# A change to a kernel

A Trainium2 kernel in raw Bass. Each change is traced through the code before it is run; then its result is given, and at the end why.

## The inputs

From the reference program:

~~~python
kernel_name = 'mk_sandwich_d1_jaxref_r4_9dda8c'
~~~

The reference program's inputs, by name, type and shape:

~~~text
L0_attn_x: float32 [1, 4096, 256]
L0_attn_ln1_g: float32 [256]
L0_attn_ln1_b: float32 [256]
L0_attn_ln2_g: float32 [256]
L0_attn_ln2_b: float32 [256]
L0_attn_att_mix_k: float32 [1, 1, 256]
L0_attn_att_mix_v: float32 [1, 1, 256]
L0_attn_att_mix_r: float32 [1, 1, 256]
L0_attn_time_decay: float32 [256]
L0_attn_time_first: float32 [256]
L0_attn_Wk: float32 [256, 256]
L0_attn_Wv: float32 [256, 256]
L0_attn_Wr: float32 [256, 256]
L0_attn_Wo: float32 [256, 256]
L0_attn_ffn_mix_k: float32 [1, 1, 256]
L0_attn_ffn_mix_r: float32 [1, 1, 256]
L0_attn_Wk_ffn: float32 [1024, 256]
L0_attn_Wr_ffn: float32 [256, 256]
L0_attn_Wv_ffn: float32 [256, 1024]
L0_ffn_w1s: float32 [256, 1024]
L0_ffn_w2s: float32 [256, 1024]
L0_ffn_w3s: float32 [1024, 256]
L0_ffn_W1: float32 [8, 256, 1024]
L0_ffn_W2: float32 [8, 256, 1024]
L0_ffn_W3: float32 [8, 1024, 256]
L0_ffn_Wg: float32 [256, 8]
~~~

## The kernel

This version passes the check below. Parts that the changes do not touch are left out, as marked.

~~~python
from contextlib import ExitStack
import concourse.bass as bass
from concourse import mybir
F32 = mybir.dt.float32
F16 = mybir.dt.float16
I32 = mybir.dt.int32
U32 = mybir.dt.uint32
ALU = mybir.AluOpType
ACT = mybir.ActivationFunctionType
AX = mybir.AxisListType
P = 128
T = 4096
C = 256
CT = C // P
F = 1024
FT = F // P
E = 8
CH = 256
TT = CH // P
NC = T // CH
NS = (T + E * (P - 1)) // P
# ... lines 22 to 28 stand in the diff
HS = 64.0
PIECE = CT * F
# ... lines 31 to 33 left out
def wait(eng, sem, value):
    if not isinstance(value, int) or value > 0:
        eng.wait_ge(sem, value)
def build(nc, a):
    ctx = ExitStack()
    with ctx:
        def sb(name, shape, dt=F32):
            return ctx.enter_context(nc.sbuf_tensor(name, [P] + list(shape), dt))
# ... lines 42 to 44 left out
        def S(name):
            if name not in sems:
                sems[name] = ctx.enter_context(nc.semaphore(name))
# ... lines 48 to 54 stand in the diff
        arena = sb("arena", [16 * PIECE], F16)
        raw = [arena[:, b * 2 * PIECE:(b + 1) * 2 * PIECE].bitcast(F32) for b in range(3)]
# ... lines 57 to 63 left out
        neg_decay = sb("neg_decay", [CT, CH])
# ... lines 65 to 75 left out
        chan = [CT, CH]
        x_in = sb("x_in", tok)
        x_res = sb("x_res", tok)
        normed = [sb(f"normed{b}", tok) for b in range(2)]
# ... lines 80 to 82 left out
        xn2T = [sb(f"xn2T{b}", [CT, CH + 1]) for b in range(2)]
        delta = sb("delta", chan)
        delta2 = sb("delta2", chan)
        mixed = [sb(f"mixed{m}", chan) for m in range(3)]
        mix_s = [sb(f"mix_s{m}", [2] + chan, F16) for m in range(3)]
        mix2_s = [sb(f"mix2_s{m}", [2] + chan, F16) for m in range(2)]
        val = sb("val", chan)
        er = sb("er", chan)
        state = sb("state", [3, CT, CH + 1])
        top, aa, bb = (state[:, n] for n in range(3))
# ... lines 93 to 103 stand in the diff
        sh_s = sb("sh_s", [2, FT, CH], F16)
        rows = [sb(f"rows{b}", [TT, ROW]) for b in range(2)]
        xf_s = sb("xf_s", [2] + chan, F16)
        gu = [sb(f"gu{b}", [2, CH]) for b in range(GUS)]
# ... lines 108 to 114 left out
        onehot = sb("onehot", [TT, E], F16)
        next_row = sb("next_row", [TT, E])
# ... lines 117 to 122 left out
        hold_pool = sb("hold_pool", [1])
        warm = sb("warm", [1])
# ... lines 125 to 130 stand in the diff
                           for b in (er, val))
# ... lines 132 to 138 stand in the diff
        slot_sum = [normed[1][:, b, :] for b in range(2)]
        slot_out = [normed[0][:, 1, :], normed2[:, 1, :]]
        slot_id = [row_of[b][:, 0:1] for b in range(2)]
        tp = [ps(f"tp{b}", [CT, CH]) for b in range(2)]
        up = [ps(f"up{b}", [2, CH]) for b in range(4)]
        yp = [ps(f"yp{b}", tok) for b in range(2)]
        x_tok = a["x"].rearrange("o (c t p) d -> (o c) p t d", c=NC, p=P)
        out_rows = a["out"].rearrange("o t d -> (o t) d")
        def tiles(w):
            return w.rearrange("(k p) n -> p k n", p=P)
# ... lines 149 to 165 stand in the diff
        def early_piece(i, p, h):
            return [(h - 1, 0 if p == 0 else 2)] if not isinstance(i, int) or 0 <= h - 1 < E else []
        def late_piece(i, p, h):
            return [(h - 1, 1)] if p == 0 and (not isinstance(i, int) or 0 <= h - 1 < E) else []
        def own_in_raw(b, until=N_OWN):
            return OWN_BUFFER[:until].count(b)
        def on(c):
            return not isinstance(c, int) or 0 <= c < NC
        def at_step(i, n):
            return isinstance(i, int) and i == n
# ... lines 176 to 198 left out
        def _(sp):
            def load_own(n):
                src, k, width, _ = pieces[n]
                b = OWN_BUFFER[n]
                if b in OWN_BUFFER[:n]:
                    sp.wait_ge(S("piece_lo"), max(o for o in range(n) if OWN_BUFFER[o] == b) + 1)
                sp.dma_start(own_raw[b][:, 0:k * width].rearrange("p (k n) -> p k n", k=k),
                             src).then_inc(S(f"piece_in{b}"), 16)
            def load_expert(e, m):
                src = tiles(a[("W1", "W2", "W3")[m]][bass.ds(e, 1)].rearrange("e k n -> (e k) n"))
                if isinstance(e, int) and e == 0:
                    sp.wait_ge(S("piece_lo"), max(n for n in range(N_OWN) if OWN_BUFFER[n] == m) + 1)
                wait(sp, S(f"expert_lo{m}"), e)
                sp.dma_start(raw[m].rearrange("p (k n) -> p k n", k=(CT, CT, FT)[m]),
                             src).then_inc(S(f"piece_in{m}"), 16)
            def store_expert(e, m):
# ... lines 215 to 231 stand in the diff
                if on(i - 1):
                    wait(sp, S("x1"), TT * (i - 1))
                    sp.dma_start(x_res[:], x_tok[bass.ds(i - 1, 1)]).then_inc(S("x_res"), 16)
                if on(i + 2):
                    wait(sp, S("normed"), TT * (i + 2))
                    sp.dma_start(x_in[:], x_tok[bass.ds(i + 2, 1)]).then_inc(S("x_in"), 16)
# ... lines 238 to 248 stand in the diff
            return pe.matmul(out, stat(1), mov(0), start=False, stop=last)
        @block.tensor
        def _(pe):
# ... lines 252 to 262 left out
            def token_major(bank, x, w, tiles, done, ready=None):
                for t in range(TT):
                    for k in range(tiles):
                        if ready and t == 0 and k % 2 == 0:
                            ready(k // 2)
                        m = three(pe, bank[:, t, :], lambda s: x[:, s, k, t * P:(t + 1) * P],
                                  lambda s: w(s, k), k == 0, k == tiles - 1)
                m.then_inc(S(done), 1)
            pe.wait_ge(S("ident"), 2)
            def step(i, p, h):
                c0, c1, c2 = i, i - 1, i - 2
                def projection(m):
# ... lines 275 to 278 left out
                    if at_step(i, 0) and m == 0:
                        pe.wait_ge(S("piece_lo"), NEEDS_KVR)
# ... lines 281 to 285 left out
                    elif on(c0 - 1):
                        wait(pe, S(("dist", "val", "er")[m]), c0)
# ... lines 288 to 315 left out
                def ranks():
                    if not on(c2):
                        return
                    if at_step(i, 2):
                        pe.wait_ge(S("triangle"), 3)
                    wait(pe, S("onehot"), TT * (c2 + 1))
                    rank = tp[0][:, 1, 0:TT * E].rearrange("p (t e) -> p t e", t=TT)
                    total = tp[0][:, 1, TT * E:2 * TT * E].rearrange("p (t e) -> p t e", t=TT)
                    for t in range(TT):
                        for before in range(t):
                            pe.matmul(rank[:, t, :], ones[:], onehot[:, before, :], start=(before == 0), stop=False)
                        pe.matmul(rank[:, t, :], below[:], onehot[:, t, :], start=(t == 0), stop=True)
                    for t in range(TT):
                        for s in range(TT):
                            m = pe.matmul(total[:, t, :], ones[:], onehot[:, s, :], start=(s == 0), stop=(s == TT - 1))
                    m.then_inc(S("rank_mm"), 1)
# ... lines 332 to 368 left out
                def receptance():
                    if not on(c1):
                        return
                    if at_step(i, 1):
                        pe.wait_ge(S("piece_lo"), NEEDS_FFN)
# ... lines 374 to 376 left out
                def channel_mix_up(q):
                    if not on(c1):
                        return
                    if at_step(i, 1):
                        pe.wait_ge(S("piece_lo"), NEEDS_FFN)
# ... lines 382 to 384 left out
                    elif q and on(c0):
                        wait(pe, S(("dist", "val", "er")[q - 1]), c0 + 1)
# ... lines 387 to 389 left out
                def channel_mix_down(q):
# ... lines 391 to 394 left out
                    if q == 0:
                        wait(pe, S("y_sh"), c1 - 1)
                    wait(pe, S("kf"), 4 * c1 + q + 1)
                    for f in (2 * q, 2 * q + 1):
                        pe.matmul(yp[1][:, 0, :], kf[:, f, 0:P], w_fv[:, f, :], start=(f == 0), stop=(f == FT - 1))
                    if q == 3:
                        for f in range(FT):
                            m = pe.matmul(yp[1][:, 1, :], kf[:, f, P:CH], w_fv[:, f, :], start=(f == 0),
                                          stop=(f == FT - 1))
                        m.then_inc(S("fv_mm"), 1)
                def output():
# ... lines 406 to 415 stand in the diff
                    if at_step(i, 2):
                        pe.wait_ge(S("piece_lo"), N_OWN)
                    wait(pe, S("x3a"), c1 + 1 if on(c1) else NC)
                    token_major(yp[1], sh_s, lambda s, k: shared_w[:, 2, s, k * C:(k + 1) * C], FT, "sh_dn_mm",
# ... lines 420 to 422 left out
                transpose_xf()
                projection(1)
# ... lines 425 to 435 stand in the diff
                transpose_next()
# ... lines 437 to 483 left out
        def _(act):
            act.dma_start(vec[:, 0:DECAY, :], a["columns"]).then_inc(S("vec_in"), 16)
            def own_hi(n):
# ... lines 487 to 489 left out
                act.activation(dst[:, 0, :], own_raw[b][:, 0:k * width], ACT.Copy,
                               scale=WS).then_inc(S("piece_hi"), 1)
            def expert_hi(e, m):
                wait(act, S(f"piece_in{m}"), 16 * (own_in_raw(m) + e + 1))
                if isinstance(e, int) and e == 0:
                    act.wait_ge(S("piece_lo"), max(n for n in range(N_OWN) if OWN_BUFFER[n] == 3 + m % 2) + 1)
# ... lines 496 to 501 left out
                act.activation(cut[m % 2][:, 0, :], raw[m], ACT.Copy, scale=WS).then_inc(S("expert_hi"), 1)
            def channel_norm(dst, bank, g, b, c, mm, done, mixes, n_mix, halo):
# ... lines 504 to 506 left out
                for k in range(CT):
                    act.activation(dst[:, k, 1:CH + 1], bank[:, k, :], ACT.Identity, bias=vec[:, b, k:k + 1],
                                   scale=vec[:, g, k:k + 1]).then_inc(S(done), 1)
            def normalized(dst, src, n, factor, offset, done):
                for t in range(TT):
                    act.activation(dst[:, t, :], src[:, t, :], ACT.Identity, bias=inv[n][:, offset, t:t + 1],
                                   scale=inv[n][:, factor, t:t + 1]).then_inc(S(done), 1)
# ... lines 514 to 524 left out
            act.activation(vec[:, MINUS_FIRST, :], vec[:, TIME_FIRST, :], ACT.Copy, scale=-1.0).then_inc(S("minus"), 1)
            act.wait_ge(S("decay"), 1)
            act.activation(vec[:, MINUS_DECAY, :], vec[:, DECAY, :], ACT.Copy, scale=-1.0).then_inc(S("minus"), 1)
            act.wait_ge(S("minus"), 2)
            act.wait_ge(S("const"), 5)
            act.wait_ge(S("state0"), 6)
            def step(i, p, h):
# ... lines 532 to 540 stand in the diff
                        wait(act, S("r_mm"), c0 + 1)
                        act.activation(er[:], up[2][:], ACT.Exp, scale=-1 / WS).then_inc(S("er"), 1)
                ABOVE = ((E_KEEP, MINUS_DECAY, -1), (E_DECAY, DECAY, 1), (E_NOW, MINUS_FIRST, -1),
                         (E_OLD, TIME_FIRST, 1))
                def above(pair):
                    if on(c0):
                        wait(act, S("dist"), c0 + 1)
                        wait(act, S("num"), c0)
                        for n, v, sign in ABOVE[2 * pair:2 * pair + 2]:
                            for k in range(CT):
                                act.activation(ex[:, n, k, :], dist[:, k, :], ACT.Relu, bias=vec[:, v, k:k + 1],
                                               scale=sign / WS).then_inc(S("above"), 1)
                def exps(pair):
                    if on(c0):
                        n = 2 * pair
                        wait(act, S("above"), 8 * c0 + 2 * n + 4)
                        act.activation(ex[:, n:n + 2], ex[:, n:n + 2], ACT.Exp, scale=-1.0).then_inc(S("exps"), 1)
# ... lines 558 to 563 left out
                def xf_hi():
                    if on(c2):
                        wait(act, S("t4_mm"), c2 + 1)
                        wait(act, S("sh_up_mm"), PAIRS * c2)
                        act.activation(xf_s[:, 0], tp[0][:], ACT.Copy).then_inc(S("xf_hi"), 1)
                def mix2_hi(m):
                    if on(c1):
# ... lines 571 to 573 left out
                        act.activation(mix2_s[m][:, 0], mixed2[m][:], ACT.Copy).then_inc(S("mix2_hi"), 1)
                def relu_up(q):
                    if on(c1):
# ... lines 577 to 579 left out
                        act.activation(relu_k[q % 2][:], up[(11 + q) % 4][:], ACT.Relu,
                                       scale=1 / WS).then_inc(S("relu"), 1)
# ... lines 582 to 587 left out
                def sigmoid():
                    if on(c1):
                        wait(act, S("r2_mm"), c1 + 1)
                        wait(act, S("x1"), TT * c1)
                        act.activation(gate_r[:], yp[0][:], ACT.Tanh, scale=0.5 / WS).then_inc(S("sig"), 1)
                def gelu(g):
                    if on(c2):
                        wait(act, S("sh_gate_mm"), PAIRS * c2 + g + 1)
                        wait(act, S("sh_lo"), PAIRS * c2 + g + 1 - GUS)
                        act.activation(gu[g % GUS][:], up[(3 + 2 * g) % 4][:], ACT.Gelu,
                                       scale=1 / WS).then_inc(S("gelu"), 1)
                def sh_hi(g):
                    if on(c2):
                        wait(act, S("gu"), PAIRS * c2 + g + 1)
# ... lines 602 to 612 stand in the diff
                        wait(act, S(("k", "v", "r")[m] + "_mm"), i + 1)
                        act.activation(mix_s[m][:, 0], mixed[m][:], ACT.Copy).then_inc(S("mix_hi"), 1)
# ... lines 615 to 619 left out
                def xf():
# ... lines 621 to 636 left out
                def y_shared():
                    if on(c2):
                        wait(act, S("sh_dn_mm"), c2 + 1)
                        wait(act, S(f"scattered{p}"), 16 * TT * (h - 1))
                        act.activation(rows[p][:, :, SHARED:SHARED + C], yp[1][:], ACT.Copy,
                                       scale=1 / (WS * HS)).then_inc(S("y_sh"), 1)
# ... lines 643 to 671 left out
                sh_hi(2)
                late_hi()
# ... lines 674 to 690 stand in the diff
                return bass.ds(act.value_load(slot_row[0:1, bass.ds(n, 1)], min_val=0, max_val=E * REGION - P), P)
            def load_weights(n, b, part, used, value):
# ... lines 693 to 697 left out
                if part == 2:
                    dst, src = expert_w[b][:, 2], w_split[bass.ds(e, 1), :, 2]
                else:
                    def half(w):
                        return w.rearrange("p m h (k n) -> p (m h k) n", k=CT)[:, :, part * F // 2:(part + 1) * F // 2]
                    dst = half(expert_w[b][:, 0:2])
                    src = half(w_split[bass.ds(e, 1), :, 0:2].rearrange("e p m h n -> (e p) m h n"))
# ... lines 705 to 711 stand in the diff
                for part in range(2):
                    load_weights(0, 0, part, "sh_up_mm", PAIRS * NC)
                act.wait_ge(S("scattered_xf"), 16 * TT)
                act.wait_ge(S("scattered0"), 16 * TT * (NC // 2))
# ... lines 716 to 721 stand in the diff
            def slot_step(j, b, h):
                if is_slot(j + 1):
                    wait(act, S("slot_t"), j + 2)
                    act.activation(slot_xs[1 - b][:, 0], tp[1 - b][:, :, 0:P], ACT.Copy).then_inc(S("slot_x_hi"), 1)
                if is_slot(j + 3):
                    load_x(j + 3, 1 - b)
                if is_slot(j):
                    load_weights(j, b, 2, "slot_dn", j - 1)
                    for q in range(2):
                        wait(act, S("slot_up"), 2 * j + q + 1)
                        wait(act, S("slot_h_lo"), 2 * j + q - 1)
                        act.activation(slot_g[q], up[2 * q][:].rearrange("p k n -> p (k n)"), ACT.Gelu,
                                       scale=1 / WS).then_inc(S("slot_gelu"), 1)
# ... lines 735 to 738 left out
                        act.activation(slot_h[b][:, 0, q * FT // 2:(q + 1) * FT // 2, :],
                                       slot_g[q].rearrange("p (f n) -> p f n", n=P),
# ... lines 741 to 749 stand in the diff
            def held(sem, value):
                wait(dve, sem, value)
# ... lines 752 to 755 left out
            dve.memset(eps_ws[:], EPS * WS * WS).then_inc(S("const"), 1)
            dve.memset(ws[:], WS).then_inc(S("const"), 1)
            dve.memset(zero[:], 0.0).then_inc(S("const"), 1)
            def own_lo(n):
                _, k, width, dst = pieces[n]
                dve.wait_ge(S("piece_hi"), n + 1)
                dve.scalar_tensor_tensor(out=dst[:, 1, :], in0=own_raw[OWN_BUFFER[n]][:, 0:k * width],
                                         scalar=WS, in1=dst[:, 0, :], op0=ALU.mult,
                                         op1=ALU.subtract).then_inc(S("piece_lo"), 1)
            def expert_lo(e, m):
                wait(dve, S("expert_hi"), 3 * e + m + 1)
                dve.scalar_tensor_tensor(out=cut[m % 2][:, 1, :], in0=raw[m], scalar=WS, in1=cut[m % 2][:, 0, :],
                                         op0=ALU.mult, op1=ALU.subtract).then_inc(S(f"expert_lo{m}"), 1)
# ... lines 769 to 774 left out
            def ln0_moments(c):
                wait(dve, S("x_in"), 16 * (c + 1))
# ... lines 777 to 808 left out
            def distances(c):
                wait(dve, S("top"), CT * (c + 1))
                dve.tensor_tensor(dist[:], up[0][:], top[:, :, 0:CH], ALU.subtract).then_inc(S("dist"), 1)
            def kept(c):
                wait(dve, S("exps"), 2 * c + 1)
                wait(dve, S("val"), c + 1)
                wait(dve, S("above"), 8 * (c + 1))
                dve.tensor_tensor(dist[:], ex[:, E_KEEP], val[:], ALU.mult).then_inc(S("kept"), 1)
# ... lines 817 to 828 left out
            def den_old(c):
                wait(dve, S("bb"), CT * (c + 1))
                wait(dve, S("exps"), 2 * (c + 1))
                dve.tensor_tensor(den[:], ex[:, E_OLD], bb[:, :, 0:CH], ALU.mult).then_inc(S("denominator"), 1)
            def den_now(c):
                wait(dve, S("denominator"), 4 * c + 1)
                dve.tensor_tensor(den[:], den[:], ex[:, E_NOW], ALU.add).then_inc(S("denominator"), 1)
            def den_r(c):
                wait(dve, S("denominator"), 4 * c + 2)
                wait(dve, S("er"), c + 1)
                dve.scalar_tensor_tensor(out=er[:], in0=er[:], scalar=1.0, in1=den[:], op0=ALU.add,
                                         op1=ALU.mult).then_inc(S("denominator"), 1)
            def divide(c):
                wait(dve, S("denominator"), 4 * c + 3)
                dve.reciprocal(er[:], er[:]).then_inc(S("denominator"), 1)
            def num_old(c):
                wait(dve, S("aa"), CT * (c + 1))
                wait(dve, S("exps"), 2 * (c + 1))
                dve.tensor_tensor(dist[:], ex[:, E_OLD], aa[:, :, 0:CH], ALU.mult).then_inc(S("old"), 1)
            def num(c):
                wait(dve, S("old"), c + 1)
                wait(dve, S("now"), c + 1)
                dve.tensor_tensor(val[:], now[:], dist[:], ALU.add).then_inc(S("num"), 1)
            def rw(c):
# ... lines 853 to 861 stand in the diff
                wait(dve, S("x3"), c)
                for t in range(TT):
                    dve.scalar_tensor_tensor(out=x2[:, t, :], in0=normed[b][:, t, :], scalar=spread[b][:, t:t + 1],
                                             in1=yp[0][:, t, :], op0=ALU.mult, op1=ALU.add).then_inc(S("x2"), 1)
# ... lines 866 to 910 left out
            def placing(c, b, h):
                flat_rank = tp[0][:, 1, 0:TT * E].rearrange("p (t e) -> p t e", t=TT)
                total = tp[0][:, 1, TT * E:2 * TT * E].rearrange("p (t e) -> p t e", t=TT)
                wait(dve, S("rank_mm"), c + 1)
                wait(dve, S("next_row"), c)
                dve.tensor_tensor(place[:], flat_rank, next_row[:], ALU.add).then_inc(S("place"), 1)
                dve.tensor_tensor(next_row[:], total, next_row[:], ALU.add).then_inc(S("next_row"), 1)
                wait(dve, S("place"), 2 * c + 1)
                dve.tensor_tensor(place[:], place[:], onehot[:], ALU.mult).then_inc(S("place"), 1)
                wait(dve, S("place"), 2 * c + 2)
                dve.tensor_reduce(row_f[:], place[:], AX.X, ALU.add).then_inc(S("row_f"), 1)
                wait(dve, S("row_f"), c + 1)
                wait(dve, S(f"scattered{b}"), 16 * TT * h)
                dve.tensor_copy(row_of[b][:], row_f[:]).then_inc(S("placed"), 1)
# ... lines 925 to 935 left out
            for k in range(CT):
                dve.tensor_scalar(neg_decay[:, k, :], neg_decay[:, k, :], vec[:, DECAY, k:k + 1], WS,
                                  ALU.subtract, ALU.mult).then_inc(S("neg_decay"), 1)
            dve.wait_ge(S("iotas"), 4)
            dve.wait_ge(S("neg_decay"), CT)
            dve.tensor_copy(next_row[:], region_row[:]).then_inc(S("first_rows"), 1)
            dve.wait_ge(S("first_rows"), 1)
            def step(i, p, h):
                c0, c1, c2 = i, i - 1, i - 2
                def shared(g):
                    if on(c2):
                        wait(dve, S("gelu"), PAIRS * c2 + g + 1)
                        wait(dve, S("sh_up_mm"), PAIRS * c2 + g + 1)
                        dve.scalar_tensor_tensor(out=gu[g % GUS][:], in0=up[(4 + 2 * g) % 4][:], scalar=HS / WS,
                                                 in1=gu[g % GUS][:], op0=ALU.mult,
                                                 op1=ALU.mult).then_inc(S("gu"), 1)
                def xf_lo():
                    if on(c2):
                        wait(dve, S("xf_hi"), c2 + 1)
                        dve.tensor_tensor(xf_s[:, 1], tp[0][:], xf_s[:, 0], ALU.subtract).then_inc(S("xf_lo"), 1)
# ... lines 956 to 962 stand in the diff
                    for e, m in late_piece(i, p, h):
                        expert_lo(e, m)
                def parts():
                    if at_step(i, NC + 1):
                        for part in range(3):
                            dve.tensor_scalar(part_f[:, part, :], row_f[:], 3.0, float(part), ALU.mult,
                                              ALU.add).then_inc(S("part_f"), 1)
                        dve.wait_ge(S("part_f"), 3)
                        dve.tensor_copy(part_of[:], part_f[:]).then_inc(S("parts"), 1)
# ... lines 972 to 976 left out
                if on(i + 1) and not at_step(i, -1):
                    ln0_moments(i + 1)
                xf_lo()
                if on(c1):
# ... lines 981 to 989 stand in the diff
                own(0)
                if on(c0):
# ... lines 992 to 1001 stand in the diff
                    den_r(c0)
# ... lines 1003 to 1008 left out
                if on(c0):
                    num(c0)
                if on(i + 1):
                    mix0(i + 1, 1 - p, 0)
                if on(c0):
                    rw(c0)
                if on(i + 1):
                    mix0(i + 1, 1 - p, 1)
# ... lines 1017 to 1032 stand in the diff
                if on(c1):
                    x3_moments(c1)
                if on(c0):
                    x2_moments(c0)
                if on(c1):
                    x1_sum(c1, 1 - p, h + p - 1)
# ... lines 1039 to 1057 stand in the diff
            def then(ins):
                count[0] += 1
# ... lines 1060 to 1064 left out
            def slots_of_experts():
                dve.wait_ge(S("next_row"), NC)
                then(dve.tensor_tensor(expert_row[:, TOKENS, :], next_row[:, 0, :], region_row[:, 0, :],
                                       ALU.subtract))
                before()
                then(dve.tensor_scalar(expert_row[:, TOKENS, :], expert_row[:, TOKENS, :], float(P - 1), None,
                                       ALU.add))
                before()
                then(dve.tensor_copy(expert_int[:, 0, :], expert_row[:, TOKENS, :]))
                before()
                then(dve.tensor_scalar(expert_int[:, 1, :], expert_int[:, 0, :], P.bit_length() - 1, None,
                                       ALU.arith_shift_right))
                before()
                then(dve.tensor_copy(expert_row[:, SLOTS, :], expert_int[:, 1, :]))
                before()
                then(dve.tensor_tensor_scan(out=expert_row[:, ENDS, :], data0=ones_row[:],
                                            data1=expert_row[:, SLOTS, :], initial=0.0, op0=ALU.mult,
                                            op1=ALU.add))
            def places_of_slots():
                then(dve.tensor_scalar(expert_row[:, GAP, 0:E - 1], expert_row[:, SLOTS, 0:E - 1], float(-P),
                                       float(REGION), ALU.mult, ALU.add))
                before()
                def per_slot(row):
                    return expert_row[:, row, 0:E - 1].unsqueeze(1).broadcast_to([P, NS, E - 1])
                then(dve.tensor_tensor(behind[:, :, 0:E - 1], iota_s[:, :, 0:E - 1], per_slot(ENDS), ALU.is_ge))
                before()
                then(dve.tensor_reduce(slot_f[:, EXPERT, :], behind[:, :, 0:E - 1], AX.X, ALU.add))
                then(dve.tensor_tensor(skipped[:, :, 0:E - 1], behind[:, :, 0:E - 1], per_slot(GAP), ALU.mult))
                before()
                then(dve.tensor_reduce(slot_f[:, SCRATCH, :], skipped[:, :, 0:E - 1], AX.X, ALU.add))
                before()
                then(dve.scalar_tensor_tensor(out=slot_f[:, FIRST, :], in0=iota_s[:, :, 0], scalar=float(P),
                                              in1=slot_f[:, SCRATCH, :], op0=ALU.mult, op1=ALU.add))
            def last_slots():
                before()
                then(dve.tensor_scalar(slot_f[:, SCRATCH, :], slot_f[:, FIRST, :], next_row[:, 0, E - 1:E], None,
                                       ALU.subtract))
                before()
                then(dve.scalar_tensor_tensor(out=slot_f[:, SCRATCH, :], in0=iota_s[:, :, 0],
                                              scalar=expert_row[:, ENDS, E - 1:E], in1=slot_f[:, SCRATCH, :],
                                              op0=ALU.is_ge, op1=ALU.mult))
                before()
                then(dve.tensor_tensor(slot_f[:, FIRST, :], slot_f[:, FIRST, :], slot_f[:, SCRATCH, :],
                                       ALU.subtract))
                before()
                dve.tensor_copy(slot_expert[:], slot_f[:, EXPERT, :]).then_inc(S("slot_table"), 1)
                dve.tensor_copy(slot_row[:], slot_f[:, FIRST, :]).then_inc(S("slot_table"), 1)
# ... lines 1112 to 1149 left out
        def _(pool):
# ... lines 1151 to 1222 left out
            def step(i, p, h):
# ... lines 1224 to 1233 left out
                def now_of():
                    if on(c0):
                        wait(pool, S("exps"), 2 * c0 + 2)
                        wait(pool, S("val"), c0 + 1)
                        pool.tensor_tensor(now[:], ex[:, E_NOW], val[:], ALU.mult).then_inc(S("now"), 1)
                def sh_lo(g):
                    if on(c2):
                        wait(pool, S("sh_hi"), PAIRS * c2 + g + 1)
                        pool.tensor_tensor(sh_s[:, 1, 2 * g:2 * g + 2, :], gu[g % GUS][:],
                                           sh_s[:, 0, 2 * g:2 * g + 2, :], ALU.subtract).then_inc(S("sh_lo"), 1)
                def mix_lo(m):
                    if on(i + 1):
                        wait(pool, S("mix_hi"), 3 * (i + 1) + m + 1)
                        pool.tensor_tensor(mix_s[m][:, 1], mixed[m][:], mix_s[m][:, 0],
                                           ALU.subtract).then_inc(S("mix_lo"), 1)
# ... lines 1249 to 1260 left out
                def scatter_part(part, done):
                    for t in range(TT):
                        pool.indirect_dma_start(
                            out=routed_rows.rearrange("r (n d) -> (r n) d", n=3),
# ... lines 1265 to 1280 stand in the diff
                        held(S("y_sh"), c2 + 1)
                        for t in range(TT):
# ... lines 1283 to 1291 stand in the diff
                sh_lo(2)
                mix_lo(0)
# ... lines 1294 to 1296 left out
                offset2()
                inverse1()
# ... lines 1299 to 1304 stand in the diff
                    n = j - 2
                    wait(pool, S("slot_mv"), n + 1)
# ... lines 1307 to 1317 left out
                if is_slot(j):
                    for q in range(2):
                        wait(pool, S("slot_h_hi"), 2 * j + q + 1)
                        hs = slot_h[b][:, :, q * FT // 2:(q + 1) * FT // 2, :]
                        pool.tensor_tensor(hs[:, 1], slot_g[q].rearrange("p (f n) -> p f n", n=P), hs[:, 0],
                                           ALU.subtract).then_inc(S("slot_h_lo"), 1)
# ... lines 1324 to 1350 left out
~~~

## The check

Each version is built for the chip and then run in the instruction-level simulator with its race detector on. The run must end, and the outputs must be finite and agree with the reference within bounds. A version can fail by a data race, a semaphore race, a deadlock, NaN or inf, wrong values, a read of memory that it has not written, or a refusal by the build. The simulator fills memory that was never written with NaN and refuses most reads of bytes that still belong to an earlier tile. The race detector takes semaphore waits and drains, with what follows from them, as order. Queue order serves between TensorE's matmuls and transposes, except in the row-tile case below; on another engine it does not order a compute instruction's write after an earlier compute instruction's read, whatever the distance. It also counts as data races, when nothing orders them, two engines on one PSUM bank and 32-partition quadrant, reads included; two matmuls from different row tiles of one tiling mode into one bank and quadrant; and two Pool instructions in which different Q7 cores both read or both write the same 16 partitions, the cores being counted from each operand's start partition. A wait on an engine's compute instruction covers its earlier compute instructions. Most reads of SBUF or PSUM bytes last written under another tensor's name are refused, padding included.

## Change 1, to the kernel above

~~~diff
--- before.py
+++ after.py
@@ -22,7 +22,7 @@
 REGION = T + CH + P
 PART = C + 4
 ROW = 3 * PART
-XF, SHARED, X1, ID, OFF = 0, PART, PART + C, PART + 2 * C, PART + 2 * C + 1
+SHARED, X1, ID, OFF, XF = 0, PART, 2 * PART, 2 * PART + 1, 2 * PART + 4
 NO_TOKEN = 2 * T
 EPS = 1e-5
 WS = 64.0
@@ -48,7 +48,8 @@
             return sems[name]
         w_split = nc.dram_tensor("w_split", (E, P, 3, 2, PIECE), F16).ap()
         routed_rows = nc.dram_tensor("routed_rows", (E * REGION, ROW), F32).ap()
-        small = {n: sb("w_" + n, [2, CT, C], F16) for n in ("k", "v", "r", "o", "fr")}
+        small = {n: sb("w_" + n, [2, CT, C], F16) for n in ("k", "v", "r", "fr")}
+        w_o = sb("w_o", [CT, C])
         w_fk = sb("w_fk", [2, CT, F], F16)
         w_fv = sb("w_fv", [FT, C])
         w_gate = sb("w_gate", [2, CT, E], F16)
@@ -93,11 +94,11 @@
         dist = sb("dist", chan)
         den, now = mixed[0:2]
         ex = sb("ex", [4, CT, CH])
-        rw_s = sb("rw_s", [2] + chan, F16)
         x2 = sb("x2", tok)
         gate_r = sb("gate_r", tok)
         relu_k = [sb(f"relu_k{b}", chan) for b in range(2)]
-        zero_row = ex.rearrange("p n k c -> p (n k c)")[:, 0:ROW]
+        zero_row = x_in.rearrange("p t d -> p (t d)")[:, 0:ROW - ID]
+        zero_rest = ex.rearrange("p n k c -> p (n k c)")[:, 2 * CT * CH:2 * CT * CH + ID]
         mixed2 = relu_k
         kf_s = sb("kf_s", [2, FT, CH], F16)
         kf = kf_s.rearrange("p h f n -> p (h f n)").bitcast(F32).rearrange("p (f n) -> p f n", f=FT)
@@ -125,6 +126,7 @@
         expert_row = sb("expert_row", [4, E])
         expert_int = sb("expert_int", [2, E], I32)
         zero_at = sb("zero_at", [E], I32)
+        end_at = sb("end_at", [E], I32)
         ones_row = sb("ones_row", [E])
         slot_f = sb("slot_f", [3, NS])
         behind, skipped = (b.rearrange("p k n -> p (k n)")[:, 0:NS * E].rearrange("p (s e) -> p s e", e=E)
@@ -132,7 +134,7 @@
         slot_expert = sb("slot_expert", [NS], I32)
         slot_row = sb("slot_row", [NS], I32)
         slot_x = [normed[0][:, 0, :], normed2[:, 0, :]]
-        slot_rest = [rows[b][:, 1, SHARED:] for b in range(2)]
+        slot_rest = [rows[b][:, 1, 0:OFF + 1] for b in range(2)]
         slot_xs = [mix_s[b][:, :, :, 0:P] for b in range(2)]
         slot_g = [ex[:, b].rearrange("p k n -> p (k n)") for b in range(2)]
         slot_h = [kf_s[:, :, :, b * P:(b + 1) * P] for b in range(2)]
@@ -149,17 +151,17 @@
         def flat(w):
             return w[:, :, :, :].rearrange("p h k n -> p h (k n)")
         pieces = [(tiles(a[n]), CT, C, flat(small[w]))
-                  for n, w in (("kT", "k"), ("vT", "v"), ("rT", "r"), ("oT", "o"), ("frT", "fr"))]
+                  for n, w in (("kT", "k"), ("vT", "v"), ("rT", "r"), ("frT", "fr"))]
         pieces.append((tiles(a["gate"]), CT, E, flat(w_gate)))
         pieces.append((tiles(a["fkT"]), CT, F, flat(w_fk)))
         for m, n in enumerate(("w1s", "w2s", "w3s")):
             pieces.append((tiles(a[n]), (CT, CT, FT)[m], (F, F, C)[m], shared_w[:, m]))
         N_OWN = len(pieces)
-        NEEDS_KVR, NEEDS_ATT, NEEDS_FFN, NEEDS_SHARED = 3, 4, 7, 9
-        OWN_HI = {(-2, 0): (0, 3), (-1, 2): (3, 5), (0, 0): (5, 7), (1, 1): (7, 9), (1, 2): (9, 10)}
-        OWN_LO = {(-2, 0): (0, 3), (-1, 1): (3, 5), (0, 0): (5, 7), (1, 1): (7, 9), (1, 2): (9, 10)}
-        OWN_LOADS = {(-1, 0): (5, 7), (0, 0): (7, 10)}
-        OWN_BUFFER = [0, 1, 2, 3, 4, 0, 1, 3, 4, 2]
+        NEEDS_KVR, NEEDS_FFN, NEEDS_SHARED = 3, 6, 8
+        OWN_HI = {(-2, 0): (0, 3), (-1, 2): (3, 4), (0, 0): (4, 6), (1, 1): (6, 8), (1, 2): (8, 9)}
+        OWN_LO = {(-2, 0): (0, 3), (-1, 1): (3, 4), (0, 0): (4, 6), (1, 1): (6, 8), (1, 2): (8, 9)}
+        OWN_LOADS = {(-1, 0): (4, 6), (0, 0): (6, 9)}
+        OWN_BUFFER = [0, 1, 2, 4, 0, 1, 3, 4, 2]
         own_raw = raw + [c.rearrange("p h n -> p (h n)").bitcast(F32) for c in cut]
         def own_pieces(when, i, part=0):
             return range(*when.get((i, part), (0, 0))) if isinstance(i, int) else ()
@@ -215,17 +217,25 @@
                 wait(sp, S(f"expert_lo{m}"), e + 1)
                 sp.dma_start(w_split[bass.ds(e, 1), :, m], cut[m % 2]).then_inc(S(f"expert_out{m}"), 16)
             sp.dma_start(x_in[:], x_tok[0]).then_inc(S("x_in"), 16)
-            for n in range(5):
+            for n in range(3):
                 load_own(n)
+            sp.dma_start(w_o[:], tiles(a["oT"])).then_inc(S("o_in"), 16)
+            load_own(3)
             sp.dma_start(w_fv[:], tiles(a["fvT"])).then_inc(S("fv_in"), 16)
             def zeros_behind_tokens():
                 sp.wait_ge(S("zero_at"), 1)
                 sp.wait_ge(S("zero_row"), 1)
-                n = CH // P + 1
+                n = 2 * CH // P + 1
                 for e in range(E):
                     at = sp.value_load(zero_at[0:1, e:e + 1], min_val=0, max_val=E * REGION - n * P)
-                    sp.dma_start(routed_rows[bass.ds(at, n * P)].rearrange("(n p) d -> p n d", p=P),
-                                 zero_row.unsqueeze(1).broadcast_to([P, n, ROW])).then_inc(S("zeroed"), 16)
+                    sp.dma_start(routed_rows[bass.ds(at, n * P), ID:].rearrange("(n p) d -> p n d", p=P),
+                                 zero_row.unsqueeze(1).broadcast_to([P, n, ROW - ID])).then_inc(S("zeroed"), 16)
+            def zeros_at_ends():
+                sp.wait_ge(S("end_at"), 1)
+                sp.wait_ge(S("zero_rest"), 1)
+                for e in range(E):
+                    at = sp.value_load(end_at[0:1, e:e + 1], min_val=0, max_val=E * REGION - P)
+                    sp.dma_start(routed_rows[bass.ds(at, P), 0:ID], zero_rest).then_inc(S("zeroed_rest"), 16)
             def step(i, p, h):
                 for n in own_pieces(OWN_LOADS, i):
                     load_own(n)
@@ -238,11 +248,14 @@
                 for e, m in early_piece(i + 1, 1 - p, h + p) + late_piece(i + 1, 1 - p, h + p):
                     load_expert(e, m)
                 for e, m in early_piece(i, p, h) + late_piece(i, p, h):
-                    if at_step(i, NC) and m == 1:
-                        zeros_behind_tokens()
                     store_expert(e, m)
+                if at_step(i, NC - 1):
+                    zeros_behind_tokens()
+                if at_step(i, NC + 1):
+                    zeros_at_ends()
             chunk_steps(sp, step)
             sp.wait_ge(S("zeroed"), 16 * E)
+            sp.wait_ge(S("zeroed_rest"), 16 * E)
         def three(pe, out, stat, mov, first, last):
             pe.matmul(out, stat(0), mov(0), start=first, stop=False)
             pe.matmul(out, stat(0), mov(1), start=False, stop=False)
@@ -406,10 +419,14 @@
                     if not on(c0):
                         return
                     if at_step(i, 0):
-                        pe.wait_ge(S("piece_lo"), NEEDS_ATT)
-                    wait(pe, S("rw_lo"), c0 + 1)
+                        pe.wait_ge(S("o_in"), 16)
+                    wait(pe, S("rw"), c0 + 1)
                     wait(pe, S("sig"), c0)
-                    token_major(yp[0], rw_s, lambda s, k: small["o"][:, s, k, :], CT, "wo_mm")
+                    for t in range(TT):
+                        for k in range(CT):
+                            m = pe.matmul(yp[0][:, t, :], val[:, k, t * P:(t + 1) * P], w_o[:, k, :], start=(k == 0),
+                                          stop=(k == CT - 1))
+                    m.then_inc(S("wo_mm"), 1)
                 def shared_down():
                     if not on(c2):
                         return
@@ -425,11 +442,11 @@
                 projection(2)
                 gate()
                 shared_gate(0)
+                if at_step(i, NC + 1):
+                    ranks()
                 shared_gate(1)
                 shared_up(0)
                 shared_up(1)
-                if at_step(i, NC + 1):
-                    ranks()
                 receptance()
                 channel_mix_up(0)
                 channel_mix_up(1)
@@ -532,9 +549,9 @@
                 c0, c1, c2 = i, i - 1, i - 2
                 def value():
                     if on(c0):
-                        wait(act, S("rw_lo"), c0)
+                        wait(act, S("wo_mm"), c0)
                         wait(act, S("v_mm"), c0 + 1)
-                        act.activation(val[:], up[1][:], ACT.Copy, scale=1 / WS).then_inc(S("val"), 1)
+                        act.activation(val[:], up[1][:], ACT.Copy).then_inc(S("val"), 1)
                 def receptance():
                     if on(c0):
                         wait(act, S("rw"), c0)
@@ -602,11 +619,6 @@
                         wait(act, S("sh_dn_mm"), c2)
                         act.activation(sh_s[:, 0, 2 * g:2 * g + 2, :], gu[g % GUS][:],
                                        ACT.Copy).then_inc(S("sh_hi"), 1)
-                def rw_hi():
-                    if on(c0):
-                        wait(act, S("rw"), c0 + 1)
-                        wait(act, S("wo_mm"), c0)
-                        act.activation(rw_s[:, 0], val[:], ACT.Copy).then_inc(S("rw_hi"), 1)
                 def mix_hi(m):
                     if on(i + 1):
                         wait(act, S("mix"), CT * (3 * (i + 1) + m + 1))
@@ -674,17 +686,18 @@
                 mix_hi(0)
                 mix_hi(1)
                 gelu(3)
-                rw_hi()
                 sh_hi(3)
                 own(2)
                 early_hi()
                 if at_step(i, NC + 1):
-                    first_slots()
+                    first_slot()
                 exp_table()
                 mix_hi(2)
                 ln2()
                 y_shared()
                 xf()
+                if at_step(i, NC + 1):
+                    second_slot()
             def expert_of(n):
                 return act.value_load(slot_expert[0:1, bass.ds(n, 1)], min_val=0, max_val=E - 1)
             def rows_of(n):
@@ -705,7 +718,7 @@
                 act.dma_start(dst, src, cond=fresh).then_inc(S(f"slot_w{part}_{b}"), 16)
             def load_x(n, b):
                 act.dma_start(slot_x[b], routed_rows[rows_of(n), XF:XF + C]).then_inc(S(f"slot_x_in{b}"), 16)
-            def first_slots():
+            def first_slot():
                 act.wait_ge(S("slot_table"), 2)
                 for m in range(3):
                     act.wait_ge(S(f"expert_out{m}"), 16 * E)
@@ -716,6 +729,7 @@
                 act.wait_ge(S("scattered1"), 16 * TT * (NC // 2 - 1))
                 for n in range(2):
                     load_x(n, n)
+            def second_slot():
                 for part in range(2):
                     load_weights(1, 1, part, "sh_up_mm", PAIRS * NC)
             chunk_steps(act, step)
@@ -741,9 +755,10 @@
                                        ACT.Copy).then_inc(S("slot_h_hi"), 1)
                     if at_step(j, 0):
                         act.wait_ge(S("scattered_rest"), 16 * TT * 2)
+                        act.wait_ge(S("zeroed_rest"), 16 * E)
                     at = rows_of(j)
                     wait(act, S("slot_done"), j - 1)
-                    act.dma_start(slot_rest[b], routed_rows[at, SHARED:]).then_inc(S(f"slot_rest_in{b}"), 16)
+                    act.dma_start(slot_rest[b], routed_rows[at, 0:OFF + 1]).then_inc(S(f"slot_rest_in{b}"), 16)
             slot_steps(act, slot_step)
         @block.vector
         def _(dve):
@@ -853,9 +868,6 @@
                 wait(dve, S("denominator"), 4 * c + 4)
                 wait(dve, S("num"), c + 1)
                 dve.tensor_tensor(val[:], val[:], er[:], ALU.mult).then_inc(S("rw"), 1)
-            def rw_lo(c):
-                wait(dve, S("rw_hi"), c + 1)
-                dve.tensor_tensor(rw_s[:, 1], val[:], rw_s[:, 0], ALU.subtract).then_inc(S("rw_lo"), 1)
             def x2_sum(c, b):
                 wait(dve, S("wo_mm"), c + 1)
                 wait(dve, S("spread"), c + 1)
@@ -956,7 +968,7 @@
                 def own(part):
                     for n in own_pieces(OWN_LO, i, part):
                         own_lo(n)
-                def early_lo():
+                def early_lo(i, p, h):
                     for e, m in early_piece(i, p, h):
                         expert_lo(e, m)
                 def late_lo():
@@ -981,9 +993,15 @@
                     mix2(c1, 1 - p)
                 if at_step(i, NC + 1):
                     gate(c2)
+                    placing(c2, p, h - 1)
+                    dve.wait_ge(S("next_row"), NC)
+                    dve.tensor_copy(end_at[:], next_row[:, 0, :]).then_inc(S("end_at"), 1)
+                    parts()
+                    slots_of_experts()
                 if on(c0):
                     scan_b(c0)
-                early_lo()
+                if not at_step(i, NC + 1):
+                    early_lo(i, p, h)
                 if on(c1):
                     mix2_lo(c1, 1)
                     mix2_lo(c1, 0)
@@ -992,10 +1010,11 @@
                     kept(c0)
                     den_old(c0)
                 shared(0)
+                if at_step(i, NC + 1):
+                    places_of_slots()
                 shared(1)
                 if at_step(i, NC + 1):
-                    placing(c2, p, h - 1)
-                    parts()
+                    last_slots()
                 if on(c0):
                     den_now(c0)
                     scan_a(c0)
@@ -1017,16 +1036,12 @@
                 if on(c2) and not at_step(i, NC + 1):
                     gate(c2)
                 late_lo()
-                if on(c0):
-                    rw_lo(c0)
                 if on(i + 1):
                     mix0(i + 1, 1 - p, 2)
                 own(1)
                 if on(c1):
                     x3_gate(c1)
                     x3_sum(c1)
-                if at_step(i, NC + 1):
-                    slots_of_experts()
                 shared(3)
                 if on(c0):
                     x2_sum(c0, p)
@@ -1039,19 +1054,20 @@
                     x1_moments(c1, 1 - p)
                 if on(c2) and not at_step(i, NC + 1):
                     placing(c2, p, h - 1)
-                if at_step(i, NC):
+                if at_step(i, NC - 1):
                     zeros_after()
                 if on(c1):
                     next_ids(c1, 1 - p)
-                if at_step(i, NC + 1):
-                    places_of_slots()
-                    last_slots()
+                if at_step(i, NC):
+                    early_lo(NC + 1, 1, h)
+                    dve.wait_ge(S("num"), NC)
+                    dve.wait_ge(S("denominator"), 4 * NC)
+                    dve.memset(zero_rest, 0.0).then_inc(S("zero_rest"), 1)
                 own(2)
             def zeros_after():
-                dve.wait_ge(S("num"), NC)
-                dve.wait_ge(S("denominator"), 4 * NC)
+                dve.wait_ge(S("normed"), TT * NC)
                 dve.memset(zero_row, 0.0).then_inc(S("zero_row"), 1)
-                dve.wait_ge(S("next_row"), NC - 1)
+                dve.wait_ge(S("next_row"), NC - 2)
                 dve.tensor_copy(zero_at[:], next_row[:, 0, :]).then_inc(S("zero_at"), 1)
             route = S("route")
             count = [0]
@@ -1265,16 +1281,9 @@
                             out_offset=bass.IndirectOffsetOnAxis(ap=part_of[:, part, t:t + 1], axis=0),
                             in_=rows[p][:, t, part * PART:(part + 1) * PART], in_offset=None).then_inc(S(done), 16)
                 def scatter():
-                    if at_step(i, NC + 1):
-                        wait(pool, S("xf"), TT * (c2 + 1))
-                        pool.wait_ge(S("zeroed"), 16 * E)
-                        pool.wait_ge(S("parts"), 1)
-                        scatter_part(0, "scattered_xf")
-                        wait(pool, S("off"), c2 + 1)
-                        pool.wait_ge(S("y_sh"), c2 + 1)
-                        scatter_part(1, "scattered_rest")
-                        scatter_part(2, "scattered_rest")
-                    elif on(c2):
+                    if on(c2) and not at_step(i, NC + 1):
+                        if at_step(i, NC):
+                            pool.wait_ge(S("zeroed"), 16 * E)
                         wait(pool, S("placed"), c2 + 1)
                         wait(pool, S("xf"), TT * (c2 + 1))
                         wait(pool, S("off"), c2 + 1)
@@ -1283,9 +1292,21 @@
                             pool.indirect_dma_start(
                                 out=routed_rows, out_offset=bass.IndirectOffsetOnAxis(ap=row_of[p][:, t:t + 1], axis=0),
                                 in_=rows[p][:, t, :], in_offset=None).then_inc(S(f"scattered{p}"), 16)
+                def scatter_expert_input():
+                    if at_step(i, NC + 1):
+                        wait(pool, S("xf"), TT * (c2 + 1))
+                        wait(pool, S("off"), c2 + 1)
+                        pool.wait_ge(S("parts"), 1)
+                        scatter_part(2, "scattered_xf")
+                def scatter_rest():
+                    if at_step(i, NC + 1):
+                        scatter_part(1, "scattered_rest")
+                        pool.wait_ge(S("y_sh"), c2 + 1)
+                        scatter_part(0, "scattered_rest")
                 delta2_of()
                 inverse0()
                 now_of()
+                scatter_expert_input()
                 sh_lo(0)
                 delta_of()
                 sh_lo(1)
@@ -1299,6 +1320,7 @@
                 mix_lo(2)
                 inverse3()
                 scatter()
+                scatter_rest()
             chunk_steps(pool, step)
             def slot_step(j, b, h):
                 if is_slot(j - 2):
~~~

### Trace

1. Hunks in order.
- Constants: the row layout becomes SHARED=0, X1=260, ID=520, OFF=521, XF=524, with PART=260 and ROW=780.
- `w_o` becomes an F32 tensor [CT, C]; `small["o"]` and `rw_s` are removed.
- `zero_row` moves to `x_in[0:260]`; the new `zero_rest` is `ex[1024:1544]`; `end_at` is new.
- `slot_rest` becomes columns 0:522.
- `pieces` drops to 9 entries and the OWN tables are renumbered.
- SP: loads `w_o` (`o_in`); `zeros_behind_tokens` uses n=5, columns ID:, at step NC-1; `zeros_at_ends` is new at step NC+1.
- PE: `output` uses fp32 `val` and `w_o`; `ranks()` moves earlier at step NC+1.
- ACT: `value` waits on `wo_mm` and drops 1/WS; `rw_hi` goes; `first_slots` is split; slot 0 waits on `zeroed_rest`.
- DVE: `rw_lo` goes; `placing`, `parts` and the slot tables move earlier; `early_lo(NC+1, 1, h)` runs at step NC; `zeros_after` moves to step NC-1.
- Pool: the `zeroed` wait moves to step NC; the last scatter is split in two.

2. Layout. Part 0 holds SHARED 0:256, part 1 holds X1 260:516, part 2 holds ID, OFF and XF 524:780. `zero_row` is 260 wide inside the 512 of `x_in`. `zero_rest` is 520 wide from 1024, which is `ex[:, 2]` plus 8 elements of `ex[:, 3]`. `slot_g` uses `ex[:, 0:2]`, so the slot phase does not touch it. Columns 256:260, 516:520 and 522:524 are padding. The old layout also had padding (256:260, 774:780) that was scattered whole. Its initialisation is left out.

3. Scale. `val` now carries WS=64, since `v` was split with WS. `w_o` is unscaled, so `yp[0]` still carries 64 overall. `kept`, `now`, `aa`, `num` and `rw` are linear in `val`, and no F16 copy of `val` remains. The matmul takes two fp32 SBUF operands of K=128, N=256, the form `kf` with `w_fv` already uses, and writes the same regions with the same start flags.

4. Removed waits on `val`. PE reads `val` after `rw >= c0+1`. The next write is `value` of chunk c0+1, which waits `wo_mm >= c0+1`, the end of those reads. The DVE reads of `val` precede `rw`, which `wo_mm` follows. Pool's `now_of` read is covered through `num`. This hazard is closed by `wait(act, S("wo_mm"), c0)`.

5. Own pieces. The indices are k0 v1 r2 fr3 gate4 fk5 w1s6 w2s7 w3s8, with buffers 0,1,2,4,0,1,3,4,2. Piece 4 waits `piece_lo` 1, piece 5 waits 2, piece 7 waits 4, piece 8 waits 3, and piece 6 is the first user of buffer 3. `own_in_raw(0..2)` stays 2 each. NEEDS_FFN=6 covers fk, NEEDS_SHARED=8 covers w2s, N_OWN=9 covers w3s. The counts agree.

6. Expert schedule. `rows[p]` waits `16*TT*(h-1)` for chunk i-2, which fits h=i//2 and p=i%2. Expert 7 has h=8: piece 0 and piece 1 at step 16, piece 2 at step 17. `early_lo(17, 1, 8)` at the end of step 16 runs `expert_lo(7, 2)` and waits `expert_hi >= 24`. Where does the 24th increment come from? The diff shows `early_hi()` unchanged in ACT's step, after `sh_hi(3)` and `own(2)`. If it acts on `early_piece(i, p, h)`, piece (7,2) is cut late in ACT's step 17, and DVE would stall at the end of step 16. ACT's step 17 needs `gu` from DVE's step 17 for `sh_hi`, which would be a cycle.

7. Test of step 6 against the passing code. DVE's `early_lo()` stands before `shared(0)` in each step. ACT's `early_hi()` stands after `sh_hi(3)`, which waits on `gu` from `shared(3)` of the same step. With the same step index the passing kernel would already deadlock, so `early_hi` must cut the piece of step i+1. SP agrees: it loads `early_piece(i + 1, ...)` in step i. So (7,2) is cut in ACT's step 16, after `sh_hi(3)` of chunk 14, which DVE's step 16 has served earlier. Its body is left out; the order above removes the cycle.

8. SP at step 15. Its loads and stores come first, then the waits on `zero_at` and `zero_row`, posted at the end of DVE's step 15. `zeros_after` needs `normed >= 32` (chunk 15, normalised at step 14) and `next_row >= 14` (`placing(13)` just before it). DVE's step 15 needs from SP only what precedes these waits. SP's step 16 loads (7,2), stores (7,0) and (7,1), and needs nothing from Pool's scatter. No cycle appears.

9. `x_in` memset. The `normed` wait orders it after ACT's reads of `x_in`. DVE's moments feed that normalisation. The last load of `x_in` is chunk 15 at step 13, so the zero DMAs read stable bytes.

10. Zero range. `zero_at` is the position after chunks 0..13. Two chunks add at most 512 rows and a slot tail 128, total 640 = 5·128. The largest offset is 3584+640 = 4224, within REGION = 4480, so regions do not overlap, and `max_val` holds. Does zeroing collide with the chunk 13 scatter? Those rows lie below `next_row`, so they are disjoint. The chunk 14 scatter at step 16 waits `zeroed >= 128`, and chunk 15's scatter follows it on Pool.

11. `zero_at` copy versus the next `next_row` write. `placing(14)` follows in step 16. An intervening DVE wait that covers the copy, or an explicit drain, is needed; `x2_sum`, `shared` chains and self-waits such as `x3` lie between, partly in omitted lines. `end_at` reads after `next_row >= NC`, and no write to `next_row` follows.

12. `zeros_at_ends` writes columns 0:520 of rows at or beyond each end, while `scatter_rest` writes rows below the end; they are disjoint. `load_x` reads XF columns, zeroed under `zeroed`, which reaches ACT through `scattered_xf`. The `slot_rest` read waits `scattered_rest >= 64` and `zeroed_rest`. Spare slots start at `next_row[E-1]`, zeroed by both passes. `zero_rest` waits `num` and `denominator`, covering the `ex` readers, Pool's included through `now`.

13. PSUM `tp[0]` at step 17. `ranks()` writes `tp[0][:, 1]` after `onehot >= 32`. DVE's `gate(15)` comes after `xf_lo`, which follows `xf_hi`, so both readers are done. PE order is `gate()`, `shared_gate(0)`, `ranks()`; DVE's `placing` now precedes `shared(0)`, and `ranks` precedes `shared_up(0)`. `shared_gate(0)` needs only `xf_lo` and older counts.

14. Pool at step 17. `scatter_expert_input` waits `xf`, `off` and `parts` before `sh_lo(0)`. `xf()` stands at the end of ACT's step, and the old `first_slots` waited on `scattered_xf` before `xf()` in step 17, so that count comes from step 16. `off` is posted in omitted code. It must precede `shared(2)` dependence on `sh_lo`. `places_of_slots` reads ENDS after `shared(0)`; `before()` inside it does not cover the first `tensor_scalar`, which reads SLOTS, already waited on.

15. Forecast. No printed line yields a certain fault. The riskiest new access is the chunk 14 scatter over freshly zeroed rows, closed by `pool.wait_ge(S("zeroed"), 16 * E)`. The residual risks are the position of `off` and the padding columns, both in omitted lines. A pass is expected.

Verdict before the run: it passes the check (chance of passing: 66 in 100).

### Result

The version passed the check. It also gave the right result on a Trainium2 chip.

## Why change 1 passed

A near version produced NaN or inf:

~~~text
NonfiniteError: routed_rows has 65520 nan elements, 98.0603448275862%
~~~

From that version to this one (the hunks that bear on the fault; 10 others are left out):

~~~diff
--- before.py
+++ after.py
@@ -94,9 +95,9 @@
         den, now = mixed[0:2]
         ex = sb("ex", [4, CT, CH])
-        rw_s = sb("rw_s", [2] + chan, F16)
         x2 = sb("x2", tok)
         gate_r = sb("gate_r", tok)
         relu_k = [sb(f"relu_k{b}", chan) for b in range(2)]
         zero_row = x_in.rearrange("p t d -> p (t d)")[:, 0:ROW - ID]
+        zero_rest = ex.rearrange("p n k c -> p (n k c)")[:, 2 * CT * CH:2 * CT * CH + ID]
         mixed2 = relu_k
         kf_s = sb("kf_s", [2, FT, CH], F16)
@@ -126,4 +127,5 @@
         expert_int = sb("expert_int", [2, E], I32)
         zero_at = sb("zero_at", [E], I32)
+        end_at = sb("end_at", [E], I32)
         ones_row = sb("ones_row", [E])
         slot_f = sb("slot_f", [3, NS])
@@ -227,4 +231,10 @@
                     sp.dma_start(routed_rows[bass.ds(at, n * P), ID:].rearrange("(n p) d -> p n d", p=P),
                                  zero_row.unsqueeze(1).broadcast_to([P, n, ROW - ID])).then_inc(S("zeroed"), 16)
+            def zeros_at_ends():
+                sp.wait_ge(S("end_at"), 1)
+                sp.wait_ge(S("zero_rest"), 1)
+                for e in range(E):
+                    at = sp.value_load(end_at[0:1, e:e + 1], min_val=0, max_val=E * REGION - P)
+                    sp.dma_start(routed_rows[bass.ds(at, P), 0:ID], zero_rest).then_inc(S("zeroed_rest"), 16)
             def step(i, p, h):
                 for n in own_pieces(OWN_LOADS, i):
@@ -242,6 +252,9 @@
                 if at_step(i, NC - 1):
                     zeros_behind_tokens()
+                if at_step(i, NC + 1):
+                    zeros_at_ends()
             chunk_steps(sp, step)
             sp.wait_ge(S("zeroed"), 16 * E)
+            sp.wait_ge(S("zeroed_rest"), 16 * E)
         def three(pe, out, stat, mov, first, last):
             pe.matmul(out, stat(0), mov(0), start=first, stop=False)
@@ -745,4 +756,5 @@
                     if at_step(j, 0):
                         act.wait_ge(S("scattered_rest"), 16 * TT * 2)
+                        act.wait_ge(S("zeroed_rest"), 16 * E)
                     at = rows_of(j)
                     wait(act, S("slot_done"), j - 1)
@@ -986,4 +995,6 @@
                     gate(c2)
                     placing(c2, p, h - 1)
+                    dve.wait_ge(S("next_row"), NC)
+                    dve.tensor_copy(end_at[:], next_row[:, 0, :]).then_inc(S("end_at"), 1)
                     parts()
                     slots_of_experts()
@@ -1052,4 +1061,7 @@
                 if at_step(i, NC):
                     early_lo(NC + 1, 1, h)
+                    dve.wait_ge(S("num"), NC)
+                    dve.wait_ge(S("denominator"), 4 * NC)
+                    dve.memset(zero_rest, 0.0).then_inc(S("zero_rest"), 1)
                 own(2)
             def zeros_after():
~~~

The weak place is the load `routed_rows[at, 0:OFF + 1]` into `slot_rest`. It reads 128 rows of 522 columns, but an expert's last slot can be only partly filled with tokens. The rule comes from the check: memory never written holds NaN, so every byte a slot loads needs a writer. `zeros_behind_tokens` clears only `ID:`, columns 520 to 779.

The near version had no writer for columns 0 to 519 behind the tokens. Its message does not name the instruction, but the numbers fit this load: 128 × 522 = 66816 elements, and 65520 = 126 × 520 is 98.06% of them. That is likely a slot with two token rows and 126 empty ones.

This version adds `zeros_at_ends`, which writes `zero_rest` over `routed_rows[bass.ds(at, P), 0:ID]` from `end_at`, the final `next_row`. 128 rows suffice: a tail has at most 127 empty rows, and `last_slots` starts spare slots at `next_row[:, 0, E - 1:E]`. The memset waits on `num` and `denominator`. The line `act.wait_ge(S("zeroed_rest"), 16 * E)` holds the load until all eight DMAs have landed; the Trainium skill's page "DMA: Bandwidth & Descriptors" states that only the full increment means the data has landed. The near version on a chip: not run.

The trace in hindsight. Step 12 decided it: `zeros_at_ends` covers columns 0:520 and the `slot_rest` load waits on `zeroed_rest`. Step 15 ranked the chunk 14 scatter riskiest; the near run points at this load instead.

Step 11 is false in "`x2_sum` ... lie between": `x2_sum` runs under `on(c0)`, so its last call is chunk 15 in step 15, before `zeros_after()`, and step 16 has none.

Step 7 (`early_hi`), step 11, step 13 (`shared_gate`) and step 14 (`xf`, `off`) rested on left-out lines. The result settles them and the padding doubt of step 2: no deadlock, race or NaN arose.

To carry over. When a change narrows the columns that a zero fill covers or moves the columns that a fixed 128-row load reads, list for the rows behind the last token who writes each loaded column, and check that the load waits on that writer's full semaphore count, directly or through another engine that waited for it.
